# A change to a kernel

A Trainium2 kernel in raw Bass. Each change is traced through the code before it is run; then its result is given, and at the end why.

## The inputs

The reference program's inputs, by name, type and shape:

~~~text
L0_attn_x: float32 [1, 2048, 256]
L0_attn_W_qkv: float32 [256, 768]
L0_attn_W_o: float32 [256, 256]
L0_ffn_w_gate_up: float32 [2048, 256]
L0_ffn_w_proj: float32 [256, 1024]
L1_attn_Wq: float32 [256, 256]
L1_attn_bq: float32 [256]
L1_attn_Wk: float32 [256, 256]
L1_attn_bk: float32 [256]
L1_attn_Wv: float32 [256, 256]
L1_attn_bv: float32 [256]
L1_attn_Wo: float32 [256, 256]
L1_attn_bo: float32 [256]
L1_ffn_w_gate: float32 [256, 1024]
L1_ffn_w_up: float32 [256, 1024]
L1_ffn_w_down: float32 [1024, 256]
~~~

## The kernel

This version passes the check below. Parts that the changes do not touch are left out, as marked.

~~~python
from collections import namedtuple
from contextlib import ExitStack
import numpy as np
import concourse.bass as bass
from concourse import mybir
F32 = mybir.dt.float32
F32R = mybir.dt.float32r
BF16 = mybir.dt.bfloat16
ALU = mybir.AluOpType
ACT = mybir.ActivationFunctionType
AX = mybir.AxisListType
P = 128
TOK = 2048
D = 256
# ... lines 15 to 17 left out
TPB = BLK // P
KD = D // P
HEADS = 16
HD = D // HEADS
# ... lines 22 to 25 left out
HG = 4
NG = HEADS // HG
# ... lines 28 to 33 left out
XROW = 2 * HD
# ... lines 35 to 76 left out
def dve_normalise(e, g, s, n, b):
# ... lines 78 to 80 left out
    for j in range(TPB):
        ins = e.tensor_scalar(g.xn[:, j, :], g.x[:, ds(b * TPB + j, 1), :].rearrange("p a d -> p (a d)"),
                              g.mv[:, j, 0:1], g.rstd[:, j:j + 1], ALU.subtract, ALU.mult)
    ins.then_inc(s.xn, 1)
def pool_rstd(e, g, s, n):
    e.wait_ge(s.var, n)
    e.tensor_tensor(g.rstd[:, :], g.var[:, :], g.mhalf[:, :], ALU.pow).then_inc(s.rstd, 1)
def pe_transpose(e, g, s, n, bank):
    e.wait_ge(s.xn, n)
    for k in range(KD):
        for j in range(TPB):
            ins = e.transpose(g.ps[:, bank + k, j * P:(j + 1) * P], g.xn[:, j, k * P:(k + 1) * P], g.ident[:, :])
    ins.then_inc(s.tr, 1)
def act_hi(e, g, s, n, bank, xh=None):
    e.wait_ge(s.tr, n)
    for k in range(KD):
        e.activation((xh or g.xh)[:, k, :], g.ps[:, bank + k, :], ACT.Copy).then_inc(s.xhi, 1)
def dve_lo(e, g, s, n, bank, xh=None, xl=None):
    for k in range(KD):
        e.wait_ge(s.xhi, (n - 1) * KD + k + 1)
        e.tensor_tensor((xl or g.xl)[:, k, :], g.ps[:, bank + k, :], (xh or g.xh)[:, k, :].bitcast(F32),
                        ALU.subtract).then_inc(s.xlo, 1)
def setup_phase(nc, g, a):
    NW = KD * 2 * HID + NCH * D
    C = 512
    with ExitStack() as ctx:
# ... lines 107 to 141 left out
        def _(e):
            for c in range(n):
# ... lines 144 to 146 left out
                e.activation(wb[:, c * C:(c + 1) * C], raw[:, c * C:(c + 1) * C], ACT.Copy).then_inc(s.wb, 1)
# ... lines 148 to 163 left out
        def _(e):
# ... lines 165 to 167 left out
            for c in range(n // 2):
# ... lines 169 to 171 left out
                e.tensor_scalar(sc[:, cs].rearrange("p (b n) -> p b n", b=2), g.ps[:, b:b + 2, :], 1.0 / GROUP, 1e-8,
                                ALU.mult, ALU.max).then_inc(s.sc, 1)
# ... lines 174 to 176 left out
                e.scalar_tensor_tensor(out=mag[:, :], in0=sc[:, cs], scalar=257.0 / 512.0, in1=ab[:, cs],
                                       op0=ALU.mult, op1=ALU.is_lt).then_inc(s.big, 1)
                e.wait_ge(s.big, c + 1)
                e.tensor_tensor(mag[:, :], mag[:, :], sc[:, cs], ALU.mult).then_inc(s.mag, 1)
                e.wait_ge(s.mag, c + 1)
                e.wait_ge(s.sgn, 2 * c + 2)
                e.tensor_tensor(what[:, :], sgn[:, cs], mag[:, :], ALU.mult).then_inc(s.wh, 1)
# ... lines 184 to 198 left out
def ffn_phase(nc, g, name, ternary, out=None, ahead=(), split=None):
# ... lines 200 to 207 left out
    with ExitStack() as ctx:
        s = named(g, nc, name, names)
        def sb(n, shape, dt):
            return ctx.enter_context(nc.sbuf_tensor(f"{name}_{n}", shape, dt))
# ... lines 212 to 321 left out
        def _(e):
# ... lines 323 to 328 left out
            def hi(b, c):
                if not is_first(b):
                    e.wait_ge(s.dn if c >= GCH else s.dnh, b)
                e.activation(hh[:, c // GCH, c % GCH, :], hs[:, c // GCH, c % GCH, :], ACT.Copy).then_inc(s.hhi, 1)
            def hi_pair(b, u, i):
# ... lines 334 to 336 left out
                e.activation(hh[:, u, 2 * i:2 * i + 2, :], ab[:, u, 2 * i:2 * i + 2, :], ACT.Copy).then_inc(s.hhi, 1)
            def normalise(b):
                e.wait_ge(s.shift, b + 1)
                if b:
                    e.wait_ge(s.tr, b)
                for j in range(TPB):
                    ins = e.activation(g.xn[:, j, :], g.x[:, following(b) * TPB + j, :], ACT.Identity,
                                       bias=shift[:, j:j + 1], scale=g.rstd[:, j:j + 1])
                ins.then_inc(s.xn, 1)
# ... lines 346 to 357 left out
            def body(b):
                for c in range(NCH):
# ... lines 360 to 367 left out
                    if split and not is_first(b):
# ... lines 369 to 373 left out
                        e.activation(hi_part, raw, ACT.Copy).then_inc(s.whi, 1)
# ... lines 375 to 377 left out
                    if not ternary and c == GCH and feeds(b):
                        normalise(b)
# ... lines 380 to 386 left out
        def _(e):
            def multiply(b, c):
# ... lines 389 to 392 left out
                e.tensor_tensor(h32[:, c // GCH, c % GCH, :], sil[:, c % 2, :], g.ps[:, slots[c] + 1, :],
                                ALU.mult).then_inc(s.mul, 1)
# ... lines 395 to 398 left out
            def choose(b, u, step):
                un = b * 2 + u
                if step == 0:
# ... lines 402 to 404 left out
                    e.tensor_tensor(win[:, 0:3, :], ab[:, u, 0:1, :].broadcast_to([P, 3, BLK]), ab[:, u, 1:4, :], ALU.is_ge)
                elif step == 1:
                    e.tensor_tensor(win[:, 3:5, :], ab[:, u, 1:2, :].broadcast_to([P, 2, BLK]), ab[:, u, 2:4, :], ALU.is_ge)
# ... lines 408 to 417 left out
                else:
                    e.wait_ge(s.rank, un + 1)
                    for m, (bound, op) in enumerate([(1.5, ALU.is_gt), (0.5, ALU.is_gt), (0.5, ALU.is_lt), (1.5, ALU.is_lt)]):
                        e.scalar_tensor_tensor(out=ab[:, u, m, :], in0=rank[:, m, :], scalar=bound, in1=h32[:, u, m, :],
                                               op0=op, op1=ALU.mult).then_inc(s.keep, 1)
# ... lines 423 to 426 left out
            def shifts(b):
# ... lines 428 to 430 left out
                e.tensor_scalar(negmean[:, :], g.mv[:, :, 0], -1.0, None, ALU.mult).then_inc(s.mean, 1)
            def mean_squares(b):
                e.wait_ge(s.sqs, b + 1)
                e.tensor_scalar(ms[:, :], g.ps[:, TB, 0:TPB], 4.0 / HID, 4.0 * RMS_EPS, ALU.mult, ALU.add).then_inc(s.ms, 1)
            def residual(b):
# ... lines 436 to 438 left out
                for j in range(TPB):
                    xt = g.x[:, ds(b * TPB + j, 1), :].rearrange("p a d -> p (a d)")
                    ins = e.scalar_tensor_tensor(out=xt, in0=g.ps[:, down_bank(b) + j // 2, (j % 2) * D:(j % 2 + 1) * D],
                                                 scalar=inv[:, j:j + 1] if ternary else 0.5, in1=xt, op0=ALU.mult, op1=ALU.add)
# ... lines 443 to 492 left out
        def _(e):
# ... lines 494 to 509 left out
            def inverse(b):
                e.wait_ge(s.ms, b + 1)
                e.tensor_tensor(inv[:, :], ms[:, :], g.mhalf[:, :], ALU.pow).then_inc(s.inv, 1)
            def body(b):
                if feeds(b):
                    pool_rstd(e, g, s, b + 1)
                    if not ternary:
                        e.wait_ge(s.mean, b + 1)
                        e.wait_ge(s.rstd, b + 1)
                        e.tensor_tensor(shift[:, :], negmean[:, :], g.rstd[:, :], ALU.mult).then_inc(s.shift, 1)
# ... lines 520 to 549 left out
Projections = namedtuple("Projections", "tensor scalar vector gpsimd sync load_k queries_stored parts_stored keys_loaded "
                         "pairs_read values_read")
def projections(nc, g, name, rope, a, sb, splits, small):
    NS = 6
# ... lines 554 to 564 left out
    own = sb("parts", [P, NS if rope else NS - 4, 2, BLK], F32R)
# ... lines 566 to 573 left out
    cp = [s.cp0, s.cp1, s.cp2, s.cp3, s.cp4, s.cp5]
    kl = [s.kl0, s.kl1, s.kl2, s.kl3]
    tab = [s.tab0, s.tab1] if rope else []
    def section(sec):
        return sec * HD + (sec == 2) * (g.bias_rows + MROWS)
    def slot(b, m):
        return (b * NM + m) % NS
    def parts(b, m):
# ... lines 582 to 584 left out
        return own[:, q, :, :] if q < NS - 4 else spare[:, 2 * (q - NS + 4):2 * (q - NS + 5), :].bitcast(F32R)
    def stored(b, m):
        return 16 * ((b * NM + m) // NS + 1)
    def tensor(e, first_products):
        def body(b):
            for m in range(NM):
# ... lines 591 to 594 left out
                for swapped in range(2 if rope else 1):
                    col = swapped * 3 * D + m * P
                    bank = 2 + 2 * (m % 2) + swapped if rope else 2 + m
                    for k in range(KD):
                        if m == 0 and not swapped and not is_first(b):
                            e.wait_ge(s.xlo, b * KD - KD + k + 1)
                        for q, (w, x) in enumerate(terms):
                            ins = e.matmul(g.ps[:, bank, :], wq[w][:, k, col:col + P], xp[x][b % 2][:, k, :],
# ... lines 603 to 627 left out
    def scalar(e):
        def body(b):
            for m in range(NM):
# ... lines 631 to 634 left out
                if b * NM + m >= NS:
                    e.wait_ge(cp[slot(b, m)], stored(b, m) - 16)
                e.activation(parts(b, m)[:, 0, :], z[:, m % 2, :] if rope else g.ps[:, 2 + m, :], ACT.Copy).then_inc(s.p0, 1)
                if m == 2 and not is_last(b):
                    act_hi(e, g, s, b + 1, 0, xh[(b + 1) % 2])
            for v in range(2):
                e.wait_ge(s.v, b * 2 + v + 1)
                e.activation(g.v[:, b * TPB + 2 * v:b * TPB + 2 * v + 2, :, 0:HD],
                             g.ps[:, 6 + v, :].rearrange("p (j h d) -> p j h d", j=2, d=HD), ACT.Copy).then_inc(s.vev, 1)
        for i, c, m in pieces:
            raw, hi, _ = splits[i]
            e.activation(hi[:, c:c + m], raw[:, c:c + m], ACT.Copy).then_inc(s.whi, 1)
# ... lines 647 to 649 left out
    def vector(e, first_maxima):
        def rotate(b, m):
# ... lines 652 to 658 left out
            e.scalar_tensor_tensor(out=z[:, m % 2, :], in0=g.ps[:, slot, :], scalar=g.bqk[:, m:m + 1], in1=cs[:, b % 2, 0, :],
                                   op0=ALU.add, op1=ALU.mult).then_inc(s.za, 1)
            if not (is_first(b) and m < 2):
                e.wait_ge(s.zc, n - 1)
            e.scalar_tensor_tensor(out=zb[:, m % 2, :], in0=g.ps[:, slot + 1, :], scalar=g.bqk[:, NM + m:NM + m + 1],
                                   in1=cs[:, b % 2, 1, :], op0=ALU.add, op1=ALU.mult).then_inc(s.za, 1)
# ... lines 665 to 696 left out
        if rope:
            one = g.one_col[0:HALF // 2 + 1, :]
            e.tensor_copy(g.one_row[:, :], one.broadcast_to([HALF // 2 + 1, P]))
            e.tensor_scalar(g.brow[:, :], one.broadcast_to([HALF // 2 + 1, 2 * D]), 0.0, None, ALU.mult).then_inc(s.brow, 1)
# ... lines 701 to 709 left out
    def gpsimd(e):
        e.memset(g.v[:, :, :, HD:HD + 1], 1.0).then_inc(s.vinit, 1)
        def body(b):
            if not is_last(b):
                pool_rstd(e, g, s, b + 1)
            for m in range(NM if rope else 0):
                e.wait_ge(s.za, 2 * (b * NM + m + 1))
                e.tensor_tensor(z[:, m % 2, :], z[:, m % 2, :], zb[:, m % 2, :], ALU.add).then_inc(s.zc, 1)
        for b in range(NB):
            body(b)
    def load_k(e, b):
        for c in range(NM // 2, NM):
            e.wait_ge(cp[slot(b, c)], stored(b, c))
        for sec in range(SECS):
            src = a["qk_scratch"][K_PARTS[sec], 1, :, ds(b * BLK, BLK)].rearrange("(h r d) t -> r d h t", r=2, d=HD)
            for r in range(2):
                row = r * HALF + section(sec)
                e.dma_start(g.kt[row:row + HD, :, ds(b * BLK, BLK)].bitcast(F32), src[r]).then_inc(kl[b], 16)
    def sync(e, first_queries):
        def tables(b):
            for t in range(2):
                e.dma_start(cs[:, b % 2, t, :], a["rope"][t, :, ds(b * BLK, BLK)]).then_inc(tab[b % 2], 16)
        for dst, src in small:
            e.dma_start(dst, src).then_inc(s.sm, 16)
        if rope:
            e.wait_ge(s.wlo, len(pieces))
            tables(0)
        for r in range(2):
            e.dma_start(g.kt[r * HALF + XROW:r * HALF + XROW + g.bias_rows + MROWS, :, :].bitcast(F32),
                        a["kx"][8 - g.bias_rows:].rearrange("x (h r) t -> r x h t", r=2)[r]).then_inc(s.vtab, 16)
        for b in range(NB):
            if rope and b < NB - 1:
                if b:
                    e.wait_ge(s.za, 2 * NM * b)
                else:
                    e.wait_ge(s.brow, 4)
                tables(b + 1)
            for m in range(NM):
                e.wait_ge(s.r1, b * NM + m + 1)
                dst = a["qk_scratch"][:, m // 2, m % 2 * P:(m % 2 + 1) * P, b * BLK:(b + 1) * BLK]
                e.dma_start(dst.rearrange("a p t -> p a t"), parts(b, m).bitcast(F32)).then_inc(cp[slot(b, m)], 16)
                if b == 1 and m == 0:
                    load_k(e, 0)
                if b == 1 and m == 1:
                    first_queries(e, 0)
                if b == 2 and m == 0:
                    first_queries(e, 1)
        first_queries(e, 2)
    def queries_stored(e, b):
        for m in range(NM // 2):
            e.wait_ge(cp[slot(b, m)], stored(b, m))
    def parts_stored(e):
        for n in range(NM * NB - NS, NM * NB):
            e.wait_ge(cp[slot(n // NM, n % NM)], stored(n // NM, n % NM))
    def keys_loaded(e, b):
        if b == 0:
            e.wait_ge(s.vtab, 32)
        e.wait_ge(kl[b], 16 * 2 * SECS)
    def pairs_read(e):
        if rope:
            e.wait_ge(s.za, 2 * NM * NB)
        else:
            e.wait_ge(s.r1, NM * NB)
    def values_read(e):
        e.wait_ge(s.vev, 2 * NB)
        e.wait_ge(s.vinit, 1)
# ... lines 776 to 782 stand in the diff
        ln = named(g, nc, f"{name}_ln", LN_SEMS)
        def sb(n, shape, dt, c=ctx):
            return c.enter_context(nc.sbuf_tensor(f"{name}_{n}", shape, dt))
        qt = sb("qt", [P, NPAIR, BLK], F32R)
        g.v = sb("v", [P, NT, HEADS, HD + 1], F32)
# ... lines 788 to 793 stand in the diff
            kv = projections(nc, g, f"{name}_kv", rope, a, lambda n, shape, dt: sb(f"kv_{n}", shape, dt, before), splits, small)
        mrow = XROW + g.bias_rows
# ... lines 796 to 801 stand in the diff
        wraw = sb("w_raw", [P, KD * 2 * HID + NCH * D], F32) if loads else None
        kflat = g.kt[:, :, :].rearrange("p a t -> p (a t)")
        QLOAD = (2 * SECS + 2) * 16
        STEPS = [(qb, hg) for qb in range(NB) for hg in range(NG)]
        NS = len(STEPS)
        first = [0]
        mbase = [0]
        for qb, _ in STEPS:
            first.append(first[-1] + TPB * (qb + 1))
            mbase.append(mbase[-1] + HG // 2 * TPB * (qb + 1))
        UNITS = first[-1]
        LAG, LEAD = 3, 4
        AHEAD = (0, 0, 1, 1, 1, 1, 2, 2)
        EARLY = mbase[1] + 2
        TAIL = first[NS - 1]
        DELAY = 2
        SHARED = ("T00", "T01", "O00", "T10", "O01", "Y14", "T11", "O10", "T20", "O11", "T21", "N0", "N1",
                  "O20", "T30", "O21", "T31", "Y15")
        wo = [t[:, :].rearrange("p (k n) -> p k n", k=KD) for t in (g.wo_h, g.wo_l)]
        def shared_bank(item):
            return SB + SHARED.index(item) % 3
        def score_bank(i):
            if i < 4 * TAIL:
                return i % SB
            n = (i - 4 * TAIL) % (SB + 1)
            return 2 * SB if n == 0 else (4 * TAIL + n - 1) % SB
        def out_parts(b, k):
            slot = (KD * b + k) % 3
            return qt[:, 2 * slot, :], qt[:, 2 * slot + 1, :]
        def where(unit):
            st = max(i for i in range(NS) if first[i] <= unit)
            return st, unit - first[st]
        def maxima_place(st):
            return max(0, 2 * (first[st] - LEAD))
        def row_place(st):
# ... lines 837 to 849 stand in the diff
            p, rest = divmod(k - mbase[st], TPB * (qb + 1))
            t, c = divmod(rest, qb + 1)
            return st, qb, p, t, c, BLK if c < qb else (t + 1) * P
        def rows_of(h):
            return slice(h % 2 * HALF, h % 2 * HALF + g.krows)
        def key_tile(st, u):
            qb = STEPS[st][0]
            return (TPB * qb + u, u * P) if u < TPB else (u - TPB, 0)
        def pv_halves(off):
            w = BLK - off
            return [(off, off + w // 2), (off + w // 2, BLK)] if w > 2 * P else [(off, BLK), None]
        def slot_bank(r):
            return SB + 2 * (r % 2)
        def ahead(i):
            return range(sum(AHEAD[:i]), sum(AHEAD[:i + 1]))
        block = ctx.enter_context(nc.Block())
        @block.tensor
        def _(e):
            free = [None, None]
            ring = 0
            read = 0
            def open_slot():
                if free[ring % 2] is not None:
                    e.wait_ge(*free[ring % 2])
                elif ring:
                    kv.values_read(e)
                else:
                    kv.pairs_read(e)
                return slot_bank(ring)
            def close_slot(sem, value):
                nonlocal ring
                free[ring % 2] = (sem, value)
                ring += 1
            def max_products(k, bank=None):
                nonlocal read
                st, qb, p, t, c, w = max_item(k)
                hg = STEPS[st][1]
                if k == mbase[st]:
                    if qb == 0:
                        e.wait_ge((s.ql, s.qnext, s.qrest, s.qrest)[hg], QLOAD)
                    else:
                        e.wait_ge(s.ql, QLOAD * (NG * (qb - 1) + hg + 2))
                    if hg == 0:
                        kv.keys_loaded(e, qb)
                own = bank is None
                if own:
                    bank = open_slot()
                elif k:
                    e.wait_ge(s.mx, k)
                pair = hg * HG // 2 + p
                for x in range(2):
                    half = slice(x * HALF, (x + 1) * HALF)
                    for m in range(2 if c == qb else 0):
                        e.matmul(g.ps[:, bank + x, w - P:w], g.tri[half, (2 + m) * P:(3 + m) * P],
                                 g.tri[half, m * P:(m + 1) * P], start=m == 0, stop=False, skip_group_check=True)
                for x in range(2):
                    e.matmul(g.ps[:, bank + x, 0:w], qt[rows_of(x), pair, t * P:(t + 1) * P],
                             g.kt[rows_of(x), pair, c * BLK:c * BLK + w], start=c < qb, stop=True,
                             skip_group_check=c == qb).then_inc(s.amm, 1)
                read += 1
                if own:
                    close_slot(s.mx, read)
            def first_products(i):
                for k in ahead(i):
                    max_products(k, 0)
            def scores(un, half):
                st, u = where(un)
                kt, off = key_tile(st, u)
                hp = STEPS[st][1] * HG // 2 + half
                if u == 0 and half == 0:
                    e.wait_ge(s.cdma, 32 * (st + 1))
                for x in range(2):
                    i = 4 * un + 2 * half + x
                    rows = slice(x * HALF, (x + 1) * HALF)
                    if i >= 4 * TAIL:
                        e.wait_ge(s.ex, i - SB)
                    elif i >= SB:
                        e.wait_ge(s.ex, i - SB + 1)
                    elif i < 2:
                        e.wait_ge(s.mx, mbase[1])
                    for c in range(2 if u < TPB else 0):
                        e.matmul(g.ps[:, score_bank(i), off:off + P], g.tri[rows, c * P:(c + 1) * P],
                                 g.tri[rows, (2 + c) * P:(3 + c) * P], start=c == 0, stop=False, skip_group_check=True)
                    e.matmul(g.ps[:, score_bank(i), off:BLK], g.kt[rows_of(x), hp, kt * P:(kt + 1) * P],
                             qt[rows_of(x), hp, off:BLK], start=u >= TPB, stop=True,
                             skip_group_check=u < TPB).then_inc(s.st, 1)
            def values(un, half):
                st, u = where(un)
                kt, off = key_tile(st, u)
                tiles = first[st + 1] - first[st]
                cols = pv_halves(off)[half]
                if half == 0:
                    e.wait_ge(s.ex, 4 * un + 4)
                    if u == 0 and st:
                        e.wait_ge(s.ose, st)
                if cols is None:
                    return
                lo, hi = cols
                for h in range(HG):
                    ins = e.matmul(g.ps[h * VW:h * VW + HD + 1, OB, lo:hi], g.v[:, kt, STEPS[st][1] * HG + h, :],
                                   pr[:, un % PB, h, lo:hi], start=u == 0 and half == 0, stop=u == tiles - 1,
                                   skip_group_check=True)
                if hi == BLK:
                    ins.then_inc(s.pv, 1)
            def maxima_rows(st):
                e.wait_ge(s.cfin, st + 1)
                psb = g.ps[:, open_slot(), :].bitcast(BF16)
                for t in range(TPB):
                    ins = e.transpose(psb[0:MROWS * HG, t * P:(t + 1) * P], crow[:, t, :], g.identb[:, :])
# ... lines 959 to 973 stand in the diff
                if n >= 3:
                    e.wait_ge(*released[SHARED[n - 3]])
                elif n == 0:
                    e.wait_ge(*free[0])
                    e.wait_ge(*free[1])
                return shared_bank(item)
# ... lines 980 to 985 stand in the diff
                for j in tiles:
                    ins = e.matmul(g.ps[r:r + HG * HD, shared_bank(item), j * P:(j + 1) * P], yv[:, b, group, j, :],
                                   g.ident[:, :], start=True, stop=True)
                if group % (NG // KD) and tiles[-1] == TPB - 1:
                    ins.then_inc(s.yt, 1)
                    released[item] = (s.ylo, KD * b + group // KD + 1)
            def out_product(b, j, bank, parts):
                for k in parts:
                    yh, yl = out_parts(b, k)
                    for q, (w, y) in enumerate([(0, yh), (0, yl), (1, yh)]):
                        ins = e.matmul(g.ps[:, bank, (j % 2) * D:(j % 2 + 1) * D], y[:, j * P:(j + 1) * P], wo[w][:, k, :],
                                       start=k == 0 and q == 0 and j % 2 == 0,
                                       stop=not rope and k == KD - 1 and q == 2, skip_group_check=True)
                if rope and KD - 1 in parts:
                    ins = e.matmul(g.ps[:, bank, (j % 2) * D:(j % 2 + 1) * D], g.one_row[:, :], g.brow[:, D:2 * D],
                                   start=False, stop=True, skip_group_check=True)
                if j % 2 and KD - 1 in parts:
                    ins.then_inc(s.po, 1)
            def project(b, j):
                item = f"O{b}{j // 2}"
                if j == 0:
                    e.wait_ge(s.ylo, KD * b + KD)
                if j % 2 == 0:
                    open_shared(item)
                out_product(b, j, shared_bank(item), range(KD))
                released[item] = (s.xres, 2 * b + j // 2 + 1)
            def normal_turn(k):
                item = f"N{k}"
                e.wait_ge(ln.xn, 1)
                bank = open_shared(item)
                for j in range(TPB):
                    ins = e.transpose(g.ps[:, bank, j * P:(j + 1) * P], g.xn[:, j, k * P:(k + 1) * P], g.ident[:, :])
                ins.then_inc(ln.tr, 1)
                released[item] = (ln.xlo, k + 1)
            kv.tensor(e, first_products)
            for k in range(mbase[1], EARLY):
                max_products(k)
            maxima_rows(0)
            for k in range(EARLY, due(0)):
# ... lines 1025 to 1031 stand in the diff
                        maxima_rows(st)
                for st in range(NS - 2):
                    if p == out_place(st):
# ... lines 1035 to 1040 stand in the diff
                u = un - TAIL
                b, q = divmod(u, TPB + 1)
                scores(un, 0)
                scores(un, 1)
                if 1 <= q and b < NB - 1:
                    project(b, q - 1)
                if u:
                    values(un - DELAY, 0)
                values(un - DELAY, 1)
                if q == 2:
                    turn(b + 1, 0, range(TPB))
                    turn(b + 1, 1, range(TPB))
                if q == 4 and b < NB - 2:
                    turn(b + 1, 2, range(TPB))
# ... lines 1055 to 1061 stand in the diff
                if u == 14:
                    turn(NB - 1, 2, range(TPB))
            for un in range(UNITS - DELAY, UNITS):
                values(un, 0)
                values(un, 1)
            e.wait_ge(s.ylo, KD * NB - 1)
# ... lines 1068 to 1074 stand in the diff
                out_product(NB - 1, j, j // 2, range(1, KD))
# ... lines 1076 to 1096 stand in the diff
                                mp[:, st % 2, :, :, 0:qb + 1].rearrange("p h t c -> p (h t) c"), AX.X, ALU.max,
                                negate=True).then_inc(s.cm, 1)
            def first_maxima(i):
# ... lines 1100 to 1118 stand in the diff
                hi, lo = out_parts(b, k)
                if n < KD * NB - 1:
                    e.wait_ge(s.yt, n + 1)
                    if n >= 3:
                        e.wait_ge(s.po, 2 * ((n - 3) // KD) + 2)
                    e.tensor_copy(hi, g.ps[:, bank, :]).then_inc(s.yhi, 1)
                e.wait_ge(s.yhi, n + 1)
                e.tensor_tensor(lo, g.ps[:, bank, :], hi.bitcast(F32), ALU.subtract).then_inc(s.ylo, 1)
            def residual(b, half, bank):
                e.wait_ge(s.po, 2 * b + half + 1)
                xt = g.x[:, b * TPB + 2 * half:b * TPB + 2 * half + 2, :].rearrange("p a d -> p (a d)")
                e.tensor_tensor(xt, g.ps[:, bank, :], xt, ALU.add).then_inc(s.xres, 1)
            def split_normal(k):
                bank = shared_bank(f"N{k}")
                e.wait_ge(ln.tr, k + 1)
                e.tensor_copy(g.xh[:, k, :], g.ps[:, bank, :]).then_inc(ln.xhi, 1)
                e.wait_ge(ln.xhi, k + 1)
                e.tensor_tensor(g.xl[:, k, :], g.ps[:, bank, :], g.xh[:, k, :].bitcast(F32), ALU.subtract).then_inc(ln.xlo, 1)
            kv.vector(e, first_maxima)
            for k in range(mbase[1], EARLY):
                maxima(k)
            ring += 1
# ... lines 1141 to 1155 stand in the diff
            split_turned(1, 0)
            normalise(NS - 2, shared_bank("Y14"))
            residual(0, 1, shared_bank("O01"))
            e.wait_ge(s.xres, 2)
            dve_stats(e, g, ln, 1, 0)
            split_turned(1, 1)
            dve_normalise(e, g, ln, 1, 0)
            residual(1, 0, shared_bank("O10"))
            split_turned(2, 0)
            residual(1, 1, shared_bank("O11"))
            split_turned(2, 1)
            split_normal(0)
            split_normal(1)
            residual(2, 0, shared_bank("O20"))
            split_turned(3, 0)
            residual(2, 1, shared_bank("O21"))
            normalise(NS - 1, shared_bank("Y15"))
# ... lines 1173 to 1183 stand in the diff
                e.tensor_copy(kflat[:, c * WC:(c + 1) * WC], wraw[:, c * WC:(c + 1) * WC]).then_inc(s.whi, 1)
            def weight_lo(c):
# ... lines 1186 to 1191 stand in the diff
                    e.wait_ge(s.ct, st)
                e.tensor_copy(cr[:, 0], whole).then_inc(s.cp, 1)
                e.wait_ge(s.cp, 3 * st + 1)
                e.tensor_tensor(rest, whole, cr[:, 0], ALU.subtract).then_inc(s.cp, 1)
                e.wait_ge(s.cp, 3 * st + 2)
# ... lines 1197 to 1202 stand in the diff
                    for c in range(4):
                        weight_hi(c)
                    e.wait_ge(s.st, 4 * first[NS - 2])
                    for c in range(4, WN):
                        weight_hi(c)
                    for c in range(2):
                        weight_lo(c)
                if loads and st == NS - 1:
                    e.wait_ge(s.st, 4 * first[NS - 1])
                    for c in range(2, WN):
                        weight_lo(c)
            pool_rstd(e, g, ln, 1)
        @block.scalar
        def _(e):
            kv.scalar(e)
            ring = EARLY - mbase[1]
            def rows(st, bank):
                e.wait_ge(s.ct, st + 1)
                if st:
                    e.wait_ge(s.cdma, 32 * st)
                psb = g.ps[:, bank, :].bitcast(BF16)
                e.activation(ctt[:, :], psb[0:MROWS * HG, 0:BLK], ACT.Copy).then_inc(s.ctc, 1)
            def exps(un, half):
                st, u = where(un)
                off = key_tile(st, u)[1]
                for x in range(2):
                    h = 2 * half + x
                    i = 4 * un + h
                    e.wait_ge(s.st, i + 1)
                    if h == 0 and un >= PB:
                        e.wait_ge(s.pv, un - PB + 1)
                    e.activation(pr[:, un % PB, h, off:BLK], g.ps[:, score_bank(i), off:BLK], ACT.Exp,
                                 scale=HD ** -0.5).then_inc(s.ex, 1)
            def copy_out(st):
                e.wait_ge(s.pv, first[st + 1])
# ... lines 1238 to 1257 stand in the diff
                if un == TAIL + 1:
                    copy_out(NS - 2)
            copy_out(NS - 1)
            e.wait_ge(s.yt, KD * NB)
            e.wait_ge(s.po, 2 * (NB - 1))
            e.activation(out_parts(NB - 1, KD - 1)[0], g.ps[:, shared_bank("T31"), :], ACT.Copy).then_inc(s.yhi, 1)
        @block.sync
        def _(e):
            def load_q(qb, hg, n, loaded):
                pairs, toks = slice(hg // 2, (hg + n) // 2), slice(qb * BLK, (qb + 1) * BLK)
                for sec in range(SECS):
                    src = a["qk_scratch"][Q_PARTS[sec], 0, hg * HD:(hg + n) * HD, toks].rearrange("(h r d) t -> r d h t", r=2, d=HD)
                    for r in range(2):
                        row = r * HALF + sec * HD + (sec == 2) * (g.bias_rows + MROWS)
                        e.dma_start(qt[row:row + HD, pairs, :].bitcast(F32), src[r]).then_inc(loaded, 16)
                for r in range(2):
                    e.dma_start(qt[r * HALF + XROW:r * HALF + mrow + MROWS, pairs, :].bitcast(F32),
                                qx[:, hg:hg + n, toks].rearrange("x (h r) t -> r x h t", r=2)[r]).then_inc(loaded, 16)
            def rows(st):
                hg = STEPS[st][1]
                e.wait_ge(s.ctc, st + 1)
                for r in range(2):
                    e.dma_start(qt[r * HALF + mrow:r * HALF + mrow + MROWS, hg * HG // 2:(hg + 1) * HG // 2, :].bitcast(F32),
                                ctt[r * MROWS * HG // 2:(r + 1) * MROWS * HG // 2, :].bitcast(F32)).then_inc(s.cdma, 16)
            def first_queries(e, part):
                if part == 0:
                    kv.queries_stored(e, 0)
                    load_q(0, 0, HG, s.ql)
                elif part == 1:
                    load_q(0, HG, HG, s.qnext)
                else:
                    load_q(0, 2 * HG, HEADS - 2 * HG, s.qrest)
            kv.sync(e, first_queries)
            rows(0)
            for st in range(NS):
                qb, hg = STEPS[st]
                if st < NS - 1:
                    rows(st + 1)
                if st < NB - 1:
                    kv.load_k(e, st + 1)
                if qb < NB - 1:
                    e.wait_ge(s.st, 4 * first[st + 1])
                    e.wait_ge(s.ql, QLOAD * (st + 1))
                    if st == 1:
                        e.wait_ge(s.qnext, QLOAD)
                    if st == 2:
                        e.wait_ge(s.qrest, QLOAD)
                    kv.queries_stored(e, qb + 1)
                    load_q(qb + 1, hg * HG, HG, s.ql)
                if loads and NG <= st < NG + WN:
                    if st == NG:
                        kv.parts_stored(e)
                        kv.values_read(e)
                    c = st - NG
                    e.dma_start(wraw[:, c * WC:(c + 1) * WC].rearrange("p (k n) -> p k n", k=loads[c][1]),
                                loads[c][0]).then_inc(s.wraw, 16)
            e.wait_ge(s.cdma, 32 * NS)
def build(nc, a, out):
    with ExitStack() as ctx:
        def sb(n, shape, dt, c=ctx):
            return c.enter_context(nc.sbuf_tensor(n, shape, dt))
        g = Shared()
        g.sems = []
        g.ps = ctx.enter_context(nc.psum_tensor("psum", [P, 8, 512], F32))
        g.x = sb("x_resident", [P, NT, D], F32)
        g.xh, g.xl, g.xn = sb("xh", [P, KD, BLK], F32R), sb("xl", [P, KD, BLK], F32R), sb("xn", [P, TPB, D], F32)
        g.cst = sb("consts", [P, 2 * P + BLK], F32)
# ... lines 1325 to 1330 left out
        g.y = sb("y", [P, NB * NG * TPB, HG * HD], F32)
# ... lines 1332 to 1338 left out
        def attention(name, rope, c):
            g.bias_rows = 0 if rope else 8
            g.krows = SECS * HD + g.bias_rows + MROWS
# ... lines 1342 to 1378 left out
def shape_constants():
# ... lines 1380 to 1401 left out
    theta = np.power(f32(10000.0), np.repeat(-np.arange(0, HD, 2, dtype=f32) / f32(HD), 2)).astype(f32)
    angle = (np.arange(TOK, dtype=f32)[:, None] * theta[None, :]).astype(f32)
    sign = np.where(np.arange(HD) % 2 == 0, f32(-1), f32(1))
    rope = np.stack([np.tile(np.cos(angle).T, (P // HD, 1)), np.tile((np.sin(angle) * sign).T, (P // HD, 1))])
# ... lines 1406 to 1440 left out
~~~

## The check

Each version is built for the chip and then run in the instruction-level simulator with its race detector on. The run must end, and the outputs must be finite and agree with the reference within bounds. A version can fail by a data race, a semaphore race, a deadlock, NaN or inf, wrong values, a read of memory that it has not written, or a refusal by the build. The simulator fills memory that was never written with NaN and refuses most reads of bytes that still belong to an earlier tile.

## Change 1, to the kernel above

~~~diff
--- before.py
+++ after.py
@@ -776,7 +776,7 @@
     return Projections(tensor, scalar, vector, gpsimd, sync, load_k, queries_stored, parts_stored, keys_loaded,
                        pairs_read, values_read)
 def attention_phase(nc, g, name, rope, a, qx, splits, small, loads=()):
-    names = "ql qnext qrest amm mx cfin cm cp ct ctc cdma st ex pv ose ot ri yt yhi ylo po xres"
+    names = "ql qnext qrest amm mx cfin cm cp ct ctc cdma st ex pv ose ot ri yt yhi ylo po xres yc yi yn yl"
     names += " wraw whi wlo" if loads else ""
     with ExitStack() as ctx:
         s = named(g, nc, name, names)
@@ -788,6 +788,7 @@
         mp = sb("maxima", [P, 2, HG, TPB, NB], F32)
         cneg = sb("cneg", [P, HG, TPB], F32)
         crem = sb("crem", [P, HG, TPB], F32)
+        minus_one = sb("minus_one", [P, TPB, HG], F32)
         crow = sb("crow", [P, TPB, MROWS * HG], BF16)
         ctt = sb("ct", [MROWS * HG, BLK], F32R)
         with ExitStack() as before:
@@ -796,6 +797,7 @@
         PB = 3
         osb = sb("o", [P, BLK], F32)
         rinv = sb("rinv", [P, TPB, HG], F32)
+        yc = sb("turned", [P, TPB, HG, HD + 1], F32)
         pr = sb("probs", [P, PB, HG, BLK], F32)
         SB, OB = 3, 7
         WC, WN = 1024, 6
@@ -837,13 +839,16 @@
             return maxima_place(st) + 2
         def out_place(st):
             return 2 * first[st + 1] + LAG + 1
+        corners = [(maxima_place(st), mbase[st + 1]) for st in range(NS)]
         def due(p):
-            for st in range(NS):
-                end = maxima_place(st)
-                if p < end:
-                    begin = maxima_place(st - 1)
-                    return mbase[st] + -(-(mbase[st + 1] - mbase[st]) * (p - begin) // (end - begin))
-            return mbase[NS]
+            for (a, c), (b, d) in zip(corners[:NG - 1], corners[1:NG]):
+                if p < b:
+                    return c + -(-(d - c) * max(0, p - a) // (b - a))
+            late = corners[NG - 1:]
+            return max([-(-((d - c) * (p - a) + c * (b - a)) // (b - a)) for a, c in late for b, d in late if a <= p < b],
+                       default=mbase[NS])
+        def due_first(p):
+            return min(due(p) + 1, due(p + 1))
         def max_item(k):
             st = max(i for i in range(NS) if mbase[i] <= k)
             qb = STEPS[st][0]
@@ -959,15 +964,13 @@
                 ins.then_inc(s.ct, 1)
                 close_slot(s.ctc, st + 1)
             def output_transposes(st, bank):
-                nonlocal read
                 e.wait_ge(s.ose, st + 1)
                 for t in range(TPB):
                     ins = e.transpose(g.ps[:, bank, t * P:(t + 1) * P], osb[:, t * P:(t + 1) * P], g.ident[:, :])
                 ins.then_inc(s.ot, 1)
-                read += 1
             def output(st):
                 output_transposes(st, open_slot())
-                close_slot(s.mx, read)
+                close_slot(s.yc, st + 1)
             released = {}
             def open_shared(item):
                 n = SHARED.index(item)
@@ -980,6 +983,9 @@
             yv = g.y[:, :, :].rearrange("p (b a t) c -> p b a t c", b=NB, a=NG)
             def turn(b, group, tiles):
                 item = f"T{b}{group // KD}"
+                e.wait_ge(s.yn, min(NS - 2, NG * b + group + 1))
+                if NG * b + group == NS - 2:
+                    e.wait_ge(s.yl, 1)
                 r = group % (NG // KD) * HG * HD
                 if group % (NG // KD) == 0 and tiles[0] == 0:
                     open_shared(item)
@@ -1025,7 +1031,7 @@
                 max_products(k)
             for p in range(2 * TAIL):
                 scores(p // 2, p % 2)
-                for k in range(due(p), due(p + 1)):
+                for k in range(due(p), due_first(p)):
                     max_products(k)
                 for st in range(1, NS):
                     if p == row_place(st):
@@ -1035,6 +1041,8 @@
                         output(st)
                 if p >= LAG:
                     values((p - LAG) // 2, (p - LAG) % 2)
+                for k in range(due_first(p), due(p + 1)):
+                    max_products(k)
                 if p >= 2 * TAIL - NG:
                     turn(0, p - 2 * TAIL + NG, range(TPB))
             for un in range(TAIL, UNITS):
@@ -1055,7 +1063,7 @@
                     turn(b + 1, 3, range(TPB))
                 if u == 3:
                     output_transposes(NS - 2, open_shared("Y14"))
-                    released["Y14"] = (s.mx, read)
+                    released["Y14"] = (s.yl, 1)
                 if u == 10:
                     normal_turn(0)
                     normal_turn(1)
@@ -1068,7 +1076,7 @@
             for j in range(TPB):
                 out_product(NB - 1, j, j // 2, range(1))
             output_transposes(NS - 1, open_shared("Y15"))
-            e.wait_ge(s.mx, read)
+            e.wait_ge(s.yl, 2)
             turn(NB - 1, 3, range(TPB))
             e.wait_ge(s.ylo, KD * NB)
             for j in range(TPB):
@@ -1076,21 +1084,19 @@
         @block.vector
         def _(e):
             ring = 0
-            read = 0
             def maxima(k, bank=None):
-                nonlocal ring, read
+                nonlocal ring
                 st, qb, p, t, c, w = max_item(k)
                 if bank is None:
                     bank = slot_bank(ring)
                     ring += 1
                 e.wait_ge(s.amm, 2 * k + 2)
                 e.tensor_reduce(mp[:, st % 2, 2 * p:2 * p + 2, t, c], g.ps[:, bank:bank + 2, 0:w], AX.X, ALU.max).then_inc(s.mx, 1)
-                read += 1
                 if k + 1 == mbase[st + 1]:
                     finish_maxima(st)
             def finish_maxima(st):
                 qb = STEPS[st][0]
-                e.wait_ge(s.mx, read)
+                e.wait_ge(s.mx, mbase[st + 1])
                 if st:
                     e.wait_ge(s.cfin, st)
                 e.tensor_reduce(cneg[:, :, :].rearrange("p h t -> p (h t)"),
@@ -1100,19 +1106,13 @@
                 for k in ahead(i):
                     maxima(k, 0)
             def normalise(st, bank):
-                nonlocal read
-                if st == 0:
-                    kv.parts_stored(e)
                 e.wait_ge(s.ot, st + 1)
-                if st == NS - 1:
-                    e.wait_ge(s.mx, read)
                 po = g.ps[:, bank, :].rearrange("p (t h w) -> p t h w", t=TPB, h=HG)
                 e.reciprocal(rinv[:, :, :], po[:, :, :, HD]).then_inc(s.ri, 1)
-                e.wait_ge(s.ri, st + 1)
+                e.wait_ge(s.ri, st - NS + 3)
                 yv = g.y[:, st * TPB:(st + 1) * TPB, :].rearrange("p t (h d) -> p t h d", h=HG)
                 e.tensor_tensor(yv, po[:, :, :, 0:HD], rinv[:, :, :].unsqueeze(3).broadcast_to([P, TPB, HG, HD]),
-                                ALU.mult).then_inc(s.mx, 1)
-                read += 1
+                                ALU.mult).then_inc(s.yl, 1)
             def split_turned(b, k):
                 n = KD * b + k
                 bank = shared_bank(f"T{b}{k}")
@@ -1141,15 +1141,16 @@
             for k in range(EARLY, due(0)):
                 maxima(k)
             for p in range(2 * TAIL):
-                for k in range(due(p), due(p + 1)):
+                for k in range(due(p), due_first(p)):
                     maxima(k)
                 for st in range(1, NS):
                     if p == row_place(st):
                         ring += 1
                 for st in range(NS - 2):
                     if p == out_place(st):
-                        normalise(st, slot_bank(ring))
                         ring += 1
+                for k in range(due_first(p), due(p + 1)):
+                    maxima(k)
             split_turned(0, 0)
             split_turned(0, 1)
             residual(0, 0, shared_bank("O00"))
@@ -1173,11 +1174,13 @@
             split_turned(3, 1)
             residual(3, 0, 0)
             residual(3, 1, 1)
-            e.wait_ge(s.mx, read)
+            e.wait_ge(s.mx, mbase[NS])
+            e.wait_ge(s.yl, 2)
             e.wait_ge(s.xres, 2 * NB)
         @block.gpsimd
         def _(e):
             kv.gpsimd(e)
+            e.memset(minus_one[:, :, :], -1.0).then_inc(s.yi, 1)
             cr = crow[:, :, :].rearrange("p t (r a h) -> p a h r t", r=2, a=MROWS)
             whole, rest = [t[:, :, :].rearrange("p (h r) t -> p h r t", r=2) for t in (cneg, crem)]
             def weight_hi(c):
@@ -1186,6 +1189,16 @@
                 e.wait_ge(s.whi, c + 1)
                 e.tensor_tensor(kflat[:, (WN + c) * WC:(WN + c + 1) * WC], wraw[:, c * WC:(c + 1) * WC],
                                 kflat[:, c * WC:(c + 1) * WC].bitcast(F32), ALU.subtract).then_inc(s.wlo, 1)
+            def normalise(st):
+                if st == 0:
+                    kv.parts_stored(e)
+                    e.wait_ge(s.yi, 1)
+                e.wait_ge(s.yc, st + 1)
+                yv = g.y[:, st * TPB:(st + 1) * TPB, :].rearrange("p t (h d) -> p t h d", h=HG)
+                e.tensor_tensor(rinv[:, :, :], yc[:, :, :, HD], minus_one[:, :, :], ALU.pow).then_inc(s.yi, 1)
+                e.wait_ge(s.yi, st + 2)
+                e.tensor_tensor(yv, yc[:, :, :, 0:HD], rinv[:, :, :].unsqueeze(3).broadcast_to([P, TPB, HG, HD]),
+                                ALU.mult).then_inc(s.yn, 1)
             for st in range(NS):
                 e.wait_ge(s.cm, st + 1)
                 if st:
@@ -1197,6 +1210,9 @@
                 e.tensor_copy(cr[:, 1], rest).then_inc(s.cp, 1)
                 e.wait_ge(s.cp, 3 * st + 3)
                 e.tensor_tensor(cr[:, 2], rest, cr[:, 1], ALU.subtract).then_inc(s.cfin, 1)
+                for out in range(NS - 2):
+                    if st < NS - 1 and maxima_place(st) <= out_place(out) < maxima_place(st + 1):
+                        normalise(out)
                 if loads and st == NS - 2:
                     e.wait_ge(s.wraw, 16 * WN)
                     e.wait_ge(s.st, 4 * first[NS - 3])
@@ -1238,20 +1254,28 @@
                 if st:
                     e.wait_ge(s.ot, st)
                 e.activation(osb[:, :], g.ps[:, OB, :], ACT.Copy).then_inc(s.ose, 1)
+            def copy_turned(st, bank):
+                e.wait_ge(s.ot, st + 1)
+                if st:
+                    e.wait_ge(s.yn, st)
+                po = g.ps[:, bank, :].rearrange("p (t h w) -> p t h w", t=TPB, h=HG)
+                e.activation(yc[:, :, :, :], po[:, :, :, 0:HD + 1], ACT.Copy).then_inc(s.yc, 1)
             rows(0, slot_bank(ring))
             ring = due(0) - mbase[1] + 1
             for p in range(2 * TAIL):
                 exps(p // 2, p % 2)
-                ring += due(p + 1) - due(p)
+                ring += due_first(p) - due(p)
                 for st in range(1, NS):
                     if p == row_place(st):
                         rows(st, slot_bank(ring))
                         ring += 1
                 for st in range(NS - 2):
                     if p == out_place(st):
+                        copy_turned(st, slot_bank(ring))
                         ring += 1
                     if p == 2 * first[st + 1] + LAG - 1:
                         copy_out(st)
+                ring += due(p + 1) - due_first(p)
             for un in range(TAIL, UNITS):
                 exps(un, 0)
                 exps(un, 1)
~~~

### Trace

1. Inventory, in diff order.
- `names` gains semaphores yc, yi, yn, yl.
- New tensors: `minus_one` (64 B, allocated outside the `before` scope) and `yc` (4*4*17*4 = 1088 B, between `rinv` and `pr`).
- `due` is rewritten over `corners`, and `due_first` is new.
- Tensor engine: outputs close their slot on yc instead of mx. `turn` waits yn and yl. Products split around `values`. Y14 is released by yl 1, and yl 2 precedes the last turn.
- Vector: `read` goes, and `finish_maxima` waits `mbase[st + 1]`. `normalise` remains only for steps 14 and 15, with sem yl and an ri offset. The loop skips outputs, and the final waits change.
- GpSimd: memset of `minus_one`, a `normalise`, and its placement after cfin.
- Scalar: `copy_turned`, and ring updates.

2. Numbers. first = 0,4,8,12,16,24,32,40,48,60,72,84,96,112,128,144,160. mbase = 0,8,16,24,32,48,64,80,96,120,144,168,192,224,256,288,320. maxima_place = 0,0,8,16,24,40,56,72,88,112,136,160,184,216,248,280. out_place = 12,20,28,36,52,68,84,100,124,148,172,196,228,260.

3. Does `due` stay monotone and meet its ends? due(0) = 16, due(15) = 31, due(16) = 32. After that the maximum of chords is the upper hull (16,32), (24,48), (88,120), (184,224), (280,320). due(279) = 319, and p >= 280 takes the default 320. Ceil is applied as `-(-(X) // n)`, so each k is issued exactly once.

4. Ring agreement. Tensor order in a trip is first product, rows, output, values, rest. Vector does first maximum, `ring += 1` for rows, `ring += 1` for outputs, then rest. Scalar adds `due_first(p) - due(p)`, then rows, `copy_turned`, then `due(p + 1) - due_first(p)`. Scalar starts at 16-8+1 = 9, which is products 8 to 15 plus row 0. All three agree at every trip, including a trip with an output.

5. Products now run earlier. Can one wait for queries that only later scores release? The first product of step s needs `load_q` at sync iteration s-4, which waits `s.st` >= 4*first[s-3]. Step 4 is issued at p = 16 and needs p >= 7. Step 8 comes near p = 67 and needs 47. Step 12 comes near 154 and needs 119. Step 15 comes at 248 and needs 191. Sync's preceding `rows(s-3)` sits at 2*first[s-3]-6, also earlier. There is slack on every one.

6. Can the vector queue run into `cfin`? `finish_maxima(st+1)` waits for GpSimd's step st, which needs `ct` >= st, the row transpose of step st-1. For mbase[9] the products reach p = 88 against row_place(6) = 58. For mbase[15] it is 248 against row_place(12) = 186. No cycle.

7. GpSimd placement. By the interval test: out 0 after st 2, 1 after 3, 2 and 3 after 4, 4 after 5, and so on to 13 after 14. All fourteen appear once, in order. Could `normalise(out)` hold back a cfin that the tensor queue needs before it issues that output? Out 3 follows st 4, blocking cfin for st 5 and hence `finish_maxima(6)`. The tensor queue stalls only past k = 80, near p = 52, while the output is at 36. Out 9 after st 10 compares 184 with 148, and out 11 after st 12 compares 248 with 196. For out 13, `maxima_rows(15)` at p = 282 needs cfin 16, and the output is at 260. Row transposes always follow the output, since out_place < maxima_place(st+1).

8. Scalar blocking: `copy_turned(st)` waits `yn` >= st. That needs GpSimd to reach `normalise(st-1)`, whose cm belongs to a step with maxima_place <= out_place(st-1), so its products are already issued. `ose` comes from `copy_out` two trips earlier.

9. Buffer `yc`. RAW: GpSimd waits `s.yc` >= st+1. WAR: Scalar waits `s.yn` >= st before overwriting. For `rinv`, outputs 2 and 3 run back to back on GpSimd. The second waits yc 4, which Scalar issues only after yn 3, so the earlier read is finished. The pow result is guarded by `s.yi` >= st+2, where the memset supplies 1 and pow number st supplies st+2. This wait matters, because the multiply reads the `rinv` that the pow before it writes.

10. Handover of `rinv` to Vector. Vector's `reciprocal` for step 14 waits only `ot` >= 15. Is `normalise(13)` finished? Tensor waited cfin 16 in `maxima_rows(15)` before Y14. That GpSimd increment comes after the yn 14 instruction in the queue, with own-semaphore waits between. The Trainium skill's PSUM page calls the GpSimdE queue strict FIFO, but its GPSIMD Engine Reference lets a core start the next instruction while others finish. Each instruction completes only when all eight cores are done with it and each core goes in order, so cfin 16 implies the earlier one. Closed.

11. The removed `wait_ge(s.mx, read)` at step 15 protected `rinv` from overwrite while step 14 reads it. Now `ot` 16 follows the tensor queue's `wait_ge(s.yl, 1)` in `turn(3, 2)` at u = 14. The read is complete by then. ri values are 1 and 2, correct with vector-only increments.

12. Reads of `g.y`. Turn n waits yn n+1 up to 14; turn 14 adds yl 1, and turn 15 follows yl 2. Every y write has its wait. Moved `kv.parts_stored` precedes GpSimd's first y write, in case the hidden `spare` is y.

13. s.mx now counts only maxima: after product k the tensor `read` is k+1, and `finish_maxima` waits mbase[st+1]. `mp` parity reuse by step st+2 follows `finish_maxima(st+1)`, which waited cfin of st. Overwriting kt with weights is gated by the unchanged `s.st` waits.

14. PSUM: an output slot is freed by yc, after Scalar's read completes; `open_shared` for T00 waits both `free` entries. GpSimd touches only SBUF. `po[:, :, :, 0:HD + 1]` is [P,4,4,17], matching `yc`. Its pow is the same form as `pool_rstd`, on positive sums, so 1/x is finite.

15. Space and aliasing: `yc` takes bytes formerly at the start of `pr`, which Scalar already wrote from p = 0, and `pr` ends 1152 B later, with the 64 B of `minus_one`. What projection buffers lie there is in left-out lines, as are the total and the count of semaphores. No printed line shows a conflict.

16. Weighing: no cycle, missing wait or count mismatch emerges. The riskiest access is Vector's `rinv` write after GpSimd's last use, closed by `e.wait_ge(s.cfin, st + 1)` at row 15 ahead of `ot` 15. Remaining doubt lies in the hidden layout under the shifted `pr`. The forecast is a pass.

Verdict before the run: it passes the check (chance of passing: 79 in 100).

### Result

The version passed the check. It also gave the right result on a Trainium2 chip.

## Why change 1 passed

A near version deadlocked:

~~~text
DeadlockException: Deadlock detected!
simulate(): machine quiescent with 12 timeline(s) still parked — deadlock:
  Core 0: ACT waits for PE, PE waits for PL, PL waits for ACT.
  The program has branches, so an instruction said to be still to come may never run.
  Core 0: ACT is stuck at I-7969 (EventSemaphore, just before kernel.py:1240): l0_att_ct (Sem155) is 2 and must be >= 3. PE I-2048 (Matmult, kernel.py:963) would add 1, but comes 4 instructions after I-2044, where PE is stuck; 13 more instructions would add to it.
[cut]
~~~

From that version to this one:

~~~diff
--- before.py
+++ after.py
@@ -1201,6 +1201,4 @@
                                 ALU.mult).then_inc(s.yn, 1)
             for st in range(NS):
-                if 2 <= st < NS - 1:
-                    normalise(st - 2)
                 e.wait_ge(s.cm, st + 1)
                 if st:
@@ -1213,4 +1211,7 @@
                 e.wait_ge(s.cp, 3 * st + 3)
                 e.tensor_tensor(cr[:, 2], rest, cr[:, 1], ALU.subtract).then_inc(s.cfin, 1)
+                for out in range(NS - 2):
+                    if st < NS - 1 and maxima_place(st) <= out_place(out) < maxima_place(st + 1):
+                        normalise(out)
                 if loads and st == NS - 2:
                     e.wait_ge(s.wraw, 16 * WN)
@@ -1227,5 +1228,4 @@
                     for c in range(2, WN):
                         weight_lo(c)
-            normalise(NS - 3)
             pool_rstd(e, g, ln, 1)
         @block.scalar
~~~

The riskiest place is where GpSimd stops for `e.wait_ge(s.yc, st + 1)` inside its new `normalise`. That queue also produces `cfin`, which the tensor queue needs in `maxima_rows`, while `yc` comes from `copy_turned` at `out_place` on the scalar queue.

The near version ran `normalise(st - 2)` ahead of `e.wait_ge(s.cm, st + 1)`. At st = 2, GpSimd wanted yc 1, issued in trip `out_place(0)` = 12. The scalar queue reaches `rows(2)` in trip 10 first and waits for ct 3. The tensor queue's `maxima_rows(2)` waits for cfin 3, which stood behind `normalise(0)`. The message names ct at 2 needing 3 and the cycle ACT, PE, PL. The PE wait on cfin 3 and the PL wait on yc 1 are likely, since the message does not print them.

Here `maxima_place(st) <= out_place(out) < maxima_place(st + 1)` puts output 0 after cfin 3. It delays only cfin 4, wanted in trip 18. Outputs 2 and 3 delay cfin 6, wanted in trip 42, after trips 28 and 36.

The deciding rule comes from the code: a queue must not wait for an event that its consumers reach only after needing that queue's next increment.

The trace in hindsight. The forecast was right. Step 7 decided it: its closing comparison, `out_place` below the next `maxima_place`, is the sound argument.

One supporting claim in step 7 is false, and two more are true but not the tightest. "The tensor queue stalls only past k = 80, near p = 52": `maxima_rows(5)` already waits for cfin 6 at p = 42, still after 36. "Out 9 after st 10 compares 184 with 148" is right for the `finish_maxima(12)` chain, which ends at mbase[13] = 224, p = 184, but `row_place(11)` = 162 comes first. For out 11, `row_place(13)` = 218 likewise comes before 248. Both are still after the outputs at 148 and 196.

Step 15 rested on left-out lines. The pass settles its doubts on space, on the aliasing under the shifted `pr` and on the semaphore count for this build.

To carry over. When work with a wait on another engine moves onto a queue that also feeds that engine's chain, compare the trip of the awaited event with the first trip that needs the queue's next increment, row waits included.
